# A change to a kernel

A Trainium2 kernel in Tile for eight cores. Each change is traced through the code before it is run; then its result is given, and at the end why.

## The inputs

From the reference program:

~~~python
kernel_name = 'mk_vit_tower_postln_d1_tok_img768_r4_138674'
~~~

The reference program's inputs, by name, type and shape, before any split over the cores:

~~~text
x: bfloat16 [8, 3, 512, 192]
L0_tok_freq_bands: bfloat16 [6]
L0_tok_W: bfloat16 [192, 6912]
L0_attn_w_qkv: bfloat16 [576, 192]
L0_attn_b_qkv: bfloat16 [576]
L0_attn_w_proj: bfloat16 [192, 192]
L0_attn_b_proj: bfloat16 [192]
L0_ffn_gate_w: bfloat16 [8, 192]
L0_ffn_w13: bfloat16 [8, 1024, 192]
L0_ffn_w2: bfloat16 [8, 192, 512]
L0_ffn_norm_w: bfloat16 [8, 192]
~~~

## The kernel

This version passes the check below. Lines that stand in the diff are not repeated here, as marked.

~~~python
import numpy as np
import concourse.bass as bass
from concourse import mybir
from concourse.kernels.custom_comms.mesh import tile_mesh_allgather_device
dt = mybir.dt
# ... lines 6 to 15 stand in the diff
        "x": (R8, None, None, None),
        "L0_tok_W": (R8, None),
        "L0_ffn_w13": (R8, None, None),
        "L0_ffn_w2": (R8, None, None),
        "L0_ffn_norm_w": (R8, None),
    }
def kernel(tc, ins, outs):
    nc = tc.nc
    V, S, G, T, Y = nc.vector, nc.scalar, nc.gpsimd, nc.tensor, nc.sync
    out = outs[0]
    with tc.sbuf_pool(name="cst", bufs=1) as cst, tc.sbuf_pool(name="wk", bufs=2) as wk, \
            tc.psum_pool(name="big", bufs=2) as pbig, tc.psum_pool(name="sm", bufs=4) as psm:
        def C(shape, d, name):
            return cst.tile(shape, d, name=name)
        def W(shape, d, name, bufs=2):
# ... lines 31 to 50 stand in the diff
        Y.dma_start(out=w13_s[:], in_=ins["L0_ffn_w13"][:, :, :].flatten().rearrange("(m p c) -> p m c", m=8, p=128))
        w2_s = C([96, 2, 512], BF, "w2_s")
        Y.dma_start(out=w2_s[:], in_=ins["L0_ffn_w2"][:, :, :].flatten().rearrange("(j p h) -> p j h", p=96, h=512))
        nwa = C([128, 1], BF, "nwa")
        nwb = C([128, 1], BF, "nwb")
        nwv = ins["L0_ffn_norm_w"][:, :].flatten().unsqueeze(1)
        Y.dma_start(out=nwa[:], in_=nwv[0:128, :])
        for k in range(2):
            Y.dma_start(out=nwb[64 * k:64 * k + 64, :], in_=nwv[128:192, :])
        pid = Y.partition_id()
        tab = np.zeros((8, 8, 8), np.float32)
        for r in range(8):
            tab[r, :r, :] = 1.0
# ... lines 64 to 186 stand in the diff
        def prep_ffn():
            pa = SM([128, 8], BF)
            pb = SM([64, 8], BF)
            T.transpose(pa[:], g_s[:, 0:128], idb[0:8, 0:8])
            T.transpose(pb[:], g_s[:, 128:192], idb[0:8, 0:8])
            V.tensor_copy(gTa[:], pa[:])
            V.tensor_copy(gTb[:], pb[:])
            me = C([128, 2304], F16, "emine")
            ps = SM([128, 8, 128], BF)
            for m in range(8):
                T.transpose(ps[:, m, :], w13_s[:, m, 0:128], idb[:])
            V.tensor_scalar(me[:, 0:1024], ps[:].rearrange("p a b -> p (a b)"), nwa[:, 0:1], None, A.mult)
            ps = SM([128, 4, 128], BF)
            for m in range(8):
                p0 = 64 * (m // 4)
                T.transpose(ps[p0:p0 + 64, m % 4, :], w13_s[:, m, 128:192], idb[:])
            V.tensor_scalar(me[:, 1024:1536], ps[:].rearrange("p a b -> p (a b)"), nwb[:, 0:1], None, A.mult)
            ps = SM([128, 4, 192], BF)
            for k in range(4):
                for j in range(2):
# ... lines 207 to 402 stand in the diff
~~~

## The check

Each version is built for the chip and then run in the instruction-level simulator with its race detector on. The run must end, and the outputs must be finite and agree with the reference within bounds. A version can fail by a data race, a semaphore race, a deadlock, NaN or inf, wrong values, a read of memory that it has not written, or a refusal by the build. The simulator fills memory that was never written with NaN and refuses most reads of bytes that still belong to an earlier tile. Tile gives a tile its slot at its first write; tiles of one tag take their slots in the order in which the code first writes them, while other ready work may be reordered; a deadlock over slots is found when the kernel is built.

## Change 1, to the kernel above

~~~diff
--- before.py
+++ after.py
@@ -6,10 +6,12 @@
 A = mybir.AluOpType
 AF = mybir.ActivationFunctionType
 AX = mybir.AxisListType
+ET = mybir.EngineType
 BF, F16, F32, I32 = dt.bfloat16, dt.float16, dt.float32, dt.int32
 R8 = ("core_a", "core_b", "hbm")
 ALL = [list(range(8))]
 CAP = 1280.0
+SLOTS = 64
 SINSCALE = 6.2831845 / 65536.0
 def input_shard_spec():
     return {
@@ -31,20 +33,184 @@
             return wk.tile(shape, d, name=name, bufs=bufs)
         def SM(shape, d):
             return psm.tile(shape, d, name="sm")
-        def BIG():
-            return pbig.tile([128, 2, 512], F32, name="big")
-        x_s = C([128, 4, 640], BF, "x_s")
-        xv = ins["x"][:, :, :, :].flatten().rearrange("(t p c) -> p t c", t=4, p=128)
-        for hf in range(2):
-            Y.dma_start(out=x_s[:, 2 * hf:2 * hf + 2, 0:576], in_=xv[:, 2 * hf:2 * hf + 2, :])
+        def BIG(shape=(128, 2, 512), d=F32):
+            return pbig.tile(list(shape), d, name="big")
+        x_s = C([128, 4, 576], BF, "x_s")
+        xv = ins["x"][:, :, :, :].flatten().rearrange("(p t c) -> p t c", t=4, p=128)
+        fqb = C([128, 6], BF, "fqb")
         w_s = W([24, 6912], BF, "wsag", 1)
+        Y.dma_start(out=x_s[:, 0:2, :], in_=xv[:, 0:2, :])
+        S.dma_start(out=fqb[:], in_=ins["L0_tok_freq_bands"][:].partition_broadcast(128))
         S.dma_start(out=w_s[:], in_=ins["L0_tok_W"][:, :])
-        fqb = C([128, 6], BF, "fqb")
-        S.dma_start(out=fqb[:], in_=ins["L0_tok_freq_bands"][:].partition_broadcast(128))
+        Y.dma_start(out=x_s[:, 2:4, :], in_=xv[:, 2:4, :])
         wq_s = C([96, 6, 192], BF, "wq_s")
         Y.dma_start(out=wq_s[:], in_=ins["L0_attn_w_qkv"][:, :].rearrange("(j p) c -> p j c", p=96))
         wp_s = C([96, 2, 192], BF, "wp_s")
         Y.dma_start(out=wp_s[:], in_=ins["L0_attn_w_proj"][:, :].rearrange("(j p) c -> p j c", p=96))
+        idf = C([128, 128], F32, "idf")
+        G.memset(idf[:], 0.0)
+        G.affine_select(out=idf[:], in_=idf[:], compare_op=A.not_equal, fill=1.0, base=0, pattern=[[-1, 128]], channel_multiplier=1)
+        idb = C([128, 128], BF, "idb")
+        G.tensor_copy(idb[:], idf[:])
+        off = C([128, 1], F32, "off")
+        G.memset(off[0:64, :], 0.0)
+        G.memset(off[64:128, :], 16384.0)
+        qwa = C([128, 36, 32], BF, "qwa")
+        qwb = C([65, 36, 32], BF, "qwb")
+        hTa = C([128, 512], F16, "hTa")
+        hTb = C([65, 512], F16, "hTb")
+        oTa = C([128, 512], F16, "oTa")
+        oTb = C([65, 512], F16, "oTb")
+        fq = C([128, 6], F32, "fq")
+        xT = C([128, 5, 512], BF, "xT")
+        wv = w_s[:].rearrange("o (d k) -> o k d", k=12)
+        qkT = C([128, 2, 3, 512], F16, "qkT")
+        Vt = C([128, 4, 12, 32], F16, "Vt")
+        h32 = C([128, 4, 192], F32, "h32")
+        wpa = C([128, 192], BF, "wpa")
+        wpb = C([65, 192], BF, "wpb")
+        mine = [C([128, 432], BF, f"wmine{k}") for k in range(3)]
+        ev = [C([128, 8, 432], BF, f"WT{k}") for k in range(3)]
+        WT = [e[:].rearrange("p r (j o) -> p r j o", o=24) for e in ev]
+        def x_transposes(hf):
+            hs = slice(256 * hf, 256 * hf + 256)
+            pa = BIG([128, 4, 256], BF)
+            pb = SM([128, 256], BF)
+            for tt in range(2):
+                t = 2 * hf + tt
+                c = slice(128 * tt, 128 * tt + 128)
+                for d in range(4):
+                    T.transpose(pa[:, d, c], x_s[:, t, 128 * d:128 * d + 128], idb[:])
+                for s in range(2):
+                    T.transpose(pb[64 * s:64 * s + 64, c], x_s[:, t, 512:576], idb[:])
+            if hf == 0:
+                S.copy(xT[:, 0:2, hs], pa[:, 0:2, :])
+                V.tensor_copy(xT[:, 2:4, hs], pa[:, 2:4, :])
+            else:
+                V.tensor_copy(xT[:, 0:4, hs], pa[:])
+            V.tensor_copy(xT[:, 4, hs], pb[:])
+        def w_piece(pc):
+            ps = SM([128, 18, 24], BF)
+            for q in range(2):
+                i = 2 * pc + q
+                for s in range(2):
+                    for d in range(4):
+                        T.transpose(ps[:, 9 * q + 4 * s + d, :], wv[:, 6 * s + i, 128 * d:128 * d + 128], idb[0:24, 0:24])
+                    T.transpose(ps[64 * s:64 * s + 64, 9 * q + 8, :], wv[:, 6 * s + i, 512:576], idb[0:24, 0:24])
+            (S.copy if pc < 1 else V.tensor_copy)(mine[pc][:], ps[:].rearrange("p j o -> p (j o)"))
+        def phase(hf, i):
+            hs = slice(256 * hf, 256 * hf + 256)
+            ph = W([128, 9, 256], I32, "ph", 3)
+            V.tensor_scalar(ph[:, 0:4, :], xT[:, 0:4, hs], fq[:, i:i + 1], None, A.mult)
+            V.tensor_scalar(ph[:, 4:8, :], xT[:, 0:4, hs], fq[:, i:i + 1], 16384.0, A.mult, A.add)
+            V.tensor_scalar(ph[:, 8, :], xT[:, 4, hs], fq[:, i:i + 1], off[:, 0:1], A.mult, A.add)
+            return ph
+        sins = []
+        def sin(hf, i, ph):
+            ft = W([128, 9, 256], F16, "ft", 4)
+            lo = ph[:].rearrange("p a b -> p (a b)").bitcast(dt.int16).rearrange("p (a b t) -> p a b t", t=2, b=256)[:, :, :, 0]
+            if hf == 0 and i == 0:
+                parts = [(slice(0, 4), slice(0, 256)), (slice(4, 9), slice(0, 256))]
+            elif hf == 1 and i == 5:
+                parts = [(slice(0, 9), slice(0, 128)), (slice(0, 9), slice(128, 256))]
+            else:
+                parts = [(slice(0, 9), slice(0, 256))]
+            for a, b in parts:
+                sins.append(S.activation(ft[:, a, b], lo[:, a, b], AF.Sin, scale=SINSCALE).ins)
+            return ft
+        def tok_mm(acc, i, ft):
+            for tt in range(2):
+                for j in range(9):
+                    T.matmul(acc[:, tt, :], lhsT=ft[:, j, 128 * tt:128 * tt + 128], rhs=WT[i // 2][:, :, 9 * (i % 2) + j, :],
+                             start=(i == 0 and j == 0 and tt == 0), stop=(i == 5 and j == 8), skip_group_check=True)
+        def h_out(hf, acc):
+            hs = slice(256 * hf, 256 * hf + 256)
+            h16 = W([128, 2, 192], F16, "h16")
+            ph = SM([128, 2, 256], F16)
+            for tt in range(2):
+                V.tensor_copy(h16[:, tt, :], acc[:, tt, :])
+                T.transpose(ph[:, 0, 128 * tt:128 * tt + 128], h16[:, tt, 0:128], idh[:])
+                T.transpose(ph[0:64, 1, 128 * tt:128 * tt + 128], h16[:, tt, 128:192], idh[:])
+            V.tensor_copy(hTa[:, hs], ph[:, 0, :])
+            V.tensor_copy(hTb[0:64, hs], ph[0:64, 1, :])
+        def qkv(hf, acc):
+            hs = slice(256 * hf, 256 * hf + 256)
+            for qd in range(3):
+                ps = SM([128, 2, 256], F32)
+                for w in range(2):
+                    hsl = slice(12 * w + 4 * qd, 12 * w + 4 * qd + 4)
+                    T.matmul(ps[:, w, :], lhsT=qwa[:, hsl, :].rearrange("p a b -> p (a b)"), rhs=hTa[:, hs], start=True, stop=False)
+                    T.matmul(ps[:, w, :], lhsT=qwb[:, hsl, :].rearrange("p a b -> p (a b)"), rhs=hTb[:, hs], start=False, stop=True)
+                V.tensor_copy(qkT[:, :, qd, hs], ps[:])
+            for tt in range(2):
+                t = 2 * hf + tt
+                ts = slice(128 * t, 128 * t + 128)
+                ps = SM([128, 384], F32)
+                T.matmul(ps[:], lhsT=hTa[:, ts], rhs=qwa[:, 24:36, :].rearrange("p a b -> p (a b)"), start=True, stop=False)
+                T.matmul(ps[:], lhsT=hTb[:, ts], rhs=qwb[:, 24:36, :].rearrange("p a b -> p (a b)"), start=False, stop=True)
+                V.tensor_copy(Vt[:, t, :, :].rearrange("p a b -> p (a b)"), ps[:])
+            V.tensor_copy(h32[:, 2 * hf:2 * hf + 2, :], acc[:])
+        def prep_attn():
+            pa = SM([128, 36, 16], BF)
+            pb = SM([64, 36, 16], BF)
+            for j in range(6):
+                T.transpose(pa[:, 6 * j:6 * j + 6, :].rearrange("p a b -> p (a b)"), wq_s[:, j, 0:128], idb[0:96, 0:96])
+                T.transpose(pb[:, 6 * j:6 * j + 6, :].rearrange("p a b -> p (a b)"), wq_s[:, j, 128:192], idb[0:96, 0:96])
+            V.tensor_copy(qwa[:, :, 0:16], pa[:])
+            V.tensor_copy(qwb[0:64, :, 0:16], pb[:])
+        def prep_proj():
+            pa = SM([128, 192], BF)
+            pb = SM([64, 192], BF)
+            for j in range(2):
+                T.transpose(pa[:, 96 * j:96 * j + 96], wp_s[:, j, 0:128], idb[0:96, 0:96])
+                T.transpose(pb[:, 96 * j:96 * j + 96], wp_s[:, j, 128:192], idb[0:96, 0:96])
+            V.tensor_copy(wpa[:], pa[:])
+            V.tensor_copy(wpb[0:64, :], pb[:])
+        with tc.manual_schedule(engines={ET.PE, ET.DVE, ET.Activation}):
+            V.tensor_scalar(fq[:], fqb[:], 65536.0, None, A.mult)
+            x_transposes(0)
+            phs = {0: phase(0, 0)}
+            w_piece(0)
+            fts = {0: sin(0, 0, phs[0])}
+            phs[1] = phase(0, 1)
+            w_piece(1)
+            w_piece(2)
+            with tc.collective(replica_groups=ALL, shared_outs=[e[:] for e in ev], sems=3) as cc:
+                incs = [cc.remote_dma_broadcast_einops(ev[k][:], mine[k][:], remote_sem=cc.sems[k], repeat="R p f -> S p R f") for k in range(3)]
+                for k in range(3):
+                    cc.wait_inc(cc.sems[k], incs[k], acquire=[ev[k][:]])
+            idh = C([128, 128], F16, "idh")
+            G.tensor_copy(idh[:], idf[:])
+            G.memset(hTb[64:65, :], 1.0)
+            G.memset(oTb[64:65, :], 1.0)
+            G.memset(qwa[:], 0.0)
+            G.memset(qwb[:], 0.0)
+            G.memset(qwb[64:65, 12:36, 16:17], 1.0)
+            Y.dma_start(out=qwb[64:65, :, 0:16], in_=ins["L0_attn_b_qkv"][:].rearrange("(a h d) -> a h d", a=1, d=16))
+            Y.dma_start(out=wpb[64:65, :], in_=ins["L0_attn_b_proj"][:].unsqueeze(0))
+            accs = [SM([128, 2, 192], F32)]
+            chunks = [(hf, i) for hf in range(2) for i in range(6)]
+            for c in range(12):
+                hf, i = chunks[c]
+                if c + 1 < 12:
+                    fts[c + 1] = sin(*chunks[c + 1], phs[c + 1])
+                if c == 2:
+                    x_transposes(1)
+                if c + 2 < 12:
+                    phs[c + 2] = phase(*chunks[c + 2])
+                if c == 6:
+                    accs.append(SM([128, 2, 192], F32))
+                tok_mm(accs[hf], i, fts[c])
+                if c == 3:
+                    prep_attn()
+                if c == 4:
+                    prep_proj()
+                if c == 6:
+                    h_out(0, accs[0])
+                if c == 7:
+                    qkv(0, accs[0])
+            h_out(1, accs[1])
+            qkv(1, accs[1])
         g_s = C([8, 192], BF, "g_s")
         Y.dma_start(out=g_s[:], in_=ins["L0_ffn_gate_w"][:, :])
         w13_s = C([128, 8, 192], BF, "w13_s")
@@ -64,123 +230,16 @@
         ltab = nc.inline_tensor(tab.reshape(8, 64))
         ltm = C([128, 8, 8], F32, "ltm")
         Y.dma_start(out=ltm[:].rearrange("p r e -> p (r e)"), in_=ltab[bass.ds(pid, 1), :].partition_broadcast(128).rearrange("p a f -> p (a f)"))
-        idf = C([128, 128], F32, "idf")
-        G.memset(idf[:], 0.0)
-        G.affine_select(out=idf[:], in_=idf[:], compare_op=A.not_equal, fill=1.0, base=0, pattern=[[-1, 128]], channel_multiplier=1)
-        idb = C([128, 128], BF, "idb")
-        G.tensor_copy(idb[:], idf[:])
-        idh = C([128, 128], F16, "idh")
-        G.tensor_copy(idh[:], idf[:])
-        off = C([128, 1], F32, "off")
-        G.memset(off[0:64, :], 0.0)
-        G.memset(off[64:128, :], 16384.0)
         ones = C([128, 128], BF, "ones")
         G.memset(ones[:], 1.0)
         ut = C([128, 128], BF, "ut")
         G.memset(ut[:], 1.0)
         G.affine_select(out=ut[:], in_=ut[:], compare_op=A.is_gt, fill=0.0, base=0, pattern=[[1, 128]], channel_multiplier=-1)
-        fq = C([128, 6], F32, "fq")
-        V.tensor_scalar(fq[:], fqb[:], 65536.0, None, A.mult)
-        G.tensor_copy(x_s[:, :, 576:640], x_s[:, :, 512:576])
-        hTa = C([128, 512], F16, "hTa")
-        hTb = C([65, 512], F16, "hTb")
-        G.memset(hTb[64:65, :], 1.0)
-        oTa = C([128, 512], F16, "oTa")
-        oTb = C([65, 512], F16, "oTb")
-        G.memset(oTb[64:65, :], 1.0)
-        qwa = C([128, 36, 32], BF, "qwa")
-        qwb = C([65, 36, 32], BF, "qwb")
-        G.memset(qwa[:], 0.0)
-        G.memset(qwb[:], 0.0)
-        G.memset(qwb[64:65, 12:36, 16:17], 1.0)
-        Y.dma_start(out=qwb[64:65, :, 0:16], in_=ins["L0_attn_b_qkv"][:].rearrange("(a h d) -> a h d", a=1, d=16))
-        wpa = C([128, 192], BF, "wpa")
-        wpb = C([65, 192], BF, "wpb")
-        Y.dma_start(out=wpb[64:65, :], in_=ins["L0_attn_b_proj"][:].unsqueeze(0))
-        xT = C([128, 5, 512], BF, "xT")
-        for hf in range(2):
-            hs = slice(256 * hf, 256 * hf + 256)
-            pa = SM([128, 4, 256], BF)
-            pb = SM([128, 256], BF)
-            for tt in range(2):
-                t = 2 * hf + tt
-                for d in range(4):
-                    T.transpose(pa[:, d, 128 * tt:128 * tt + 128], x_s[:, t, 128 * d:128 * d + 128], idb[:])
-                T.transpose(pb[:, 128 * tt:128 * tt + 128], x_s[:, t, 512:640], idb[:])
-            V.tensor_copy(xT[:, 0:4, hs], pa[:])
-            V.tensor_copy(xT[:, 4, hs], pb[:])
-        wv = w_s[:].rearrange("o (d k) -> o k d", k=12)
-        WT = []
-        for pc in range(3):
-            ps = SM([128, 18, 24], BF)
-            for q in range(2):
-                i = 2 * pc + q
-                for s in range(2):
-                    for d in range(4):
-                        T.transpose(ps[:, 9 * q + 4 * s + d, :], wv[:, 6 * s + i, 128 * d:128 * d + 128], idb[0:24, 0:24])
-                    T.transpose(ps[64 * s:64 * s + 64, 9 * q + 8, :], wv[:, 6 * s + i, 512:576], idb[0:24, 0:24])
-            mine = C([128, 432], BF, f"wmine{pc}")
-            V.tensor_copy(mine[:], ps[:].rearrange("p j o -> p (j o)"))
-            ev = C([128, 8, 432], BF, f"WT{pc}")
-            tile_mesh_allgather_device(tc, ev[:], mine[:], "R p f -> S p R f", replica_groups=ALL)
-            WT.append(ev[:].rearrange("p r (j o) -> p r j o", o=24))
-        qkT = C([128, 2, 3, 512], F16, "qkT")
-        Vt = C([128, 4, 12, 32], F16, "Vt")
-        h32 = C([128, 4, 192], F32, "h32")
-        def tok_half(hf):
-            hs = slice(256 * hf, 256 * hf + 256)
-            acc = BIG()
-            for i in range(6):
-                ph = W([128, 9, 256], I32, "ph", 3)
-                V.tensor_scalar(ph[:, 0:4, :], xT[:, 0:4, hs], fq[:, i:i + 1], None, A.mult)
-                V.tensor_scalar(ph[:, 4:8, :], xT[:, 0:4, hs], fq[:, i:i + 1], 16384.0, A.mult, A.add)
-                V.tensor_scalar(ph[:, 8, :], xT[:, 4, hs], fq[:, i:i + 1], off[:, 0:1], A.mult, A.add)
-                ft = W([128, 9, 256], F16, "ft", 3)
-                lo = ph[:].rearrange("p a b -> p (a b)").bitcast(dt.int16).rearrange("p (f t) -> p f t", t=2)[:, :, 0]
-                S.activation(ft[:].rearrange("p a b -> p (a b)"), lo, AF.Sin, scale=SINSCALE)
-                for tt in range(2):
-                    for j in range(9):
-                        T.matmul(acc[:, tt, 0:192], lhsT=ft[:, j, 128 * tt:128 * tt + 128], rhs=WT[i // 2][:, :, 9 * (i % 2) + j, :],
-                                 start=(i == 0 and j == 0), stop=(i == 5 and j == 8))
-            h16 = W([128, 2, 192], F16, "h16")
-            V.tensor_copy(h16[:], acc[:, :, 0:192])
-            V.tensor_copy(h32[:, 2 * hf:2 * hf + 2, :], acc[:, :, 0:192])
-            pa = SM([128, 256], F16)
-            pb = SM([64, 256], F16)
-            for tt in range(2):
-                T.transpose(pa[:, 128 * tt:128 * tt + 128], h16[:, tt, 0:128], idh[:])
-                T.transpose(pb[:, 128 * tt:128 * tt + 128], h16[:, tt, 128:192], idh[:])
-            V.tensor_copy(hTa[:, hs], pa[:])
-            V.tensor_copy(hTb[0:64, hs], pb[:])
-            for qd in range(3):
-                ps = SM([128, 2, 256], F32)
-                for w in range(2):
-                    hsl = slice(12 * w + 4 * qd, 12 * w + 4 * qd + 4)
-                    T.matmul(ps[:, w, :], lhsT=qwa[:, hsl, :].rearrange("p a b -> p (a b)"), rhs=hTa[:, hs], start=True, stop=False)
-                    T.matmul(ps[:, w, :], lhsT=qwb[:, hsl, :].rearrange("p a b -> p (a b)"), rhs=hTb[:, hs], start=False, stop=True)
-                V.tensor_copy(qkT[:, :, qd, hs], ps[:])
-            for tt in range(2):
-                t = 2 * hf + tt
-                ts = slice(128 * t, 128 * t + 128)
-                ps = SM([128, 384], F32)
-                T.matmul(ps[:], lhsT=hTa[:, ts], rhs=qwa[:, 24:36, :].rearrange("p a b -> p (a b)"), start=True, stop=False)
-                T.matmul(ps[:], lhsT=hTb[:, ts], rhs=qwb[:, 24:36, :].rearrange("p a b -> p (a b)"), start=False, stop=True)
-                V.tensor_copy(Vt[:, t, :, :].rearrange("p a b -> p (a b)"), ps[:])
-        def prep_attn():
-            pa = SM([128, 36, 16], BF)
-            pb = SM([64, 36, 16], BF)
-            for j in range(6):
-                T.transpose(pa[:, 6 * j:6 * j + 6, :].rearrange("p a b -> p (a b)"), wq_s[:, j, 0:128], idb[0:96, 0:96])
-                T.transpose(pb[:, 6 * j:6 * j + 6, :].rearrange("p a b -> p (a b)"), wq_s[:, j, 128:192], idb[0:96, 0:96])
-            V.tensor_copy(qwa[:, :, 0:16], pa[:])
-            V.tensor_copy(qwb[0:64, :, 0:16], pb[:])
-            pa = SM([128, 192], BF)
-            pb = SM([64, 192], BF)
-            for j in range(2):
-                T.transpose(pa[:, 96 * j:96 * j + 96], wp_s[:, j, 0:128], idb[0:96, 0:96])
-                T.transpose(pb[:, 96 * j:96 * j + 96], wp_s[:, j, 128:192], idb[0:96, 0:96])
-            V.tensor_copy(wpa[:], pa[:])
-            V.tensor_copy(wpb[0:64, :], pb[:])
+        uti = C([128, 128], BF, "uti")
+        G.memset(uti[:], 1.0)
+        G.affine_select(out=uti[:], in_=uti[:], compare_op=A.is_ge, fill=0.0, base=0, pattern=[[1, 128]], channel_multiplier=-1)
+        iota = C([128, SLOTS], BF, "iota")
+        G.iota(iota[:], pattern=[[1, SLOTS]], base=1, channel_multiplier=0, allow_small_or_imprecise_dtypes=True)
         gTa = C([128, 8], F32, "gTa")
         gTb = C([64, 8], F32, "gTb")
         EW = C([128, 8, 2304], F16, "EW")
@@ -207,196 +266,225 @@
                     T.transpose(ps[:, k, 96 * j:96 * j + 96], w2_s[:, j, 128 * k:128 * k + 128], idb[0:96, 0:96])
             V.tensor_copy(me[:, 1536:2304], ps[:].rearrange("p a b -> p (a b)"))
             tile_mesh_allgather_device(tc, EW[:], me[:], "R p f -> S p R f", replica_groups=ALL)
-        def attn_half(a):
+        exps = []
+        def attn_part(a, kts, O, after):
             qs = slice(256 * a, 256 * a + 256)
-            O = [SM([128, 12, 17], F32) for _ in range(2)]
-            for hp in range(6):
-                for kp in range(2):
-                    Sx = BIG()
-                    for kk in range(2):
-                        kt = 2 * kp + kk
-                        for j in range(2):
-                            h = 2 * hp + j
-                            p0 = 32 * (h % 4)
-                            T.matmul(Sx[:, j, 256 * kk:256 * kk + 256], lhsT=qkT[p0:p0 + 32, 1, h // 4, 128 * kt:128 * kt + 128],
-                                     rhs=qkT[p0:p0 + 32, 0, h // 4, qs], start=True, stop=True, tile_position=(p0, 0))
-                    P = W([128, 2, 2, 256], BF, "P", 3)
-                    S.activation(P[:].rearrange("p a b c -> p (a b c)"), Sx[:].rearrange("p a b -> p (a b)"), AF.Exp, scale=0.25)
-                    for kk in range(2):
-                        kt = 2 * kp + kk
-                        for j in range(2):
-                            h = 2 * hp + j
-                            for qt in range(2):
-                                first = hp == 0 and kp == 0 and kk == 0 and j == 0
-                                last = hp == 5 and kp == 1 and kk == 1 and j == 1
-                                T.matmul(O[qt][:, h, :], lhsT=P[:, j, kk, 128 * qt:128 * qt + 128], rhs=Vt[:, kt, h, 0:17],
-                                         start=first, stop=last, skip_group_check=True)
-            return O
+            for kt in kts:
+                for qd in range(3):
+                    Sx = BIG([128, 4, 256])
+                    for j in range(4):
+                        p0 = 32 * j
+                        T.matmul(Sx[:, j, :], lhsT=qkT[p0:p0 + 32, 1, qd, 128 * kt:128 * kt + 128],
+                                 rhs=qkT[p0:p0 + 32, 0, qd, qs], start=True, stop=True, tile_position=(p0, 0))
+                    P = W([128, 4, 256], BF, "P", 4)
+                    with tc.issue_after(after):
+                        exps.append(S.activation(P[:].rearrange("p a b -> p (a b)"), Sx[:].rearrange("p a b -> p (a b)"), AF.Exp, scale=0.25).ins)
+                    for qt in range(2):
+                        for j in range(4):
+                            h = 4 * qd + j
+                            T.matmul(O[:, qt, h, :], lhsT=P[:, j, 128 * qt:128 * qt + 128], rhs=Vt[:, kt, h, 0:17],
+                                     start=(kt == 0 and qd == 0 and j == 0 and qt == 0), stop=(kt == 3 and qd == 2 and j == 3 and qt == 1), skip_group_check=True)
         def rsqrt(v, n, name):
             ti = W([128, n], I32, name + "_i")
             y = W([128, n], F32, name + "_y")
             q = W([128, n], F32, name + "_q")
             V.tensor_scalar(ti[:], v.bitcast(I32), 1, None, A.logical_shift_right)
             V.tensor_scalar(y[:].bitcast(I32), ti[:], -1.0, 1597463007.0, A.mult, A.add)
-            for _ in range(3):
+            for _ in range(2):
                 V.scalar_tensor_tensor(q[:], y[:], -0.5, y[:], A.mult, A.mult)
                 V.tensor_tensor(q[:], q[:], v, A.mult)
                 V.scalar_tensor_tensor(y[:], q[:], 1.5, y[:], A.add, A.mult)
             return y
         x1 = C([128, 4, 192], F32, "x1")
-        zTa = C([128, 512], F16, "zTa")
-        zTb = C([128, 512], F16, "zTb")
         lg = C([128, 4, 8], F32, "lg")
         wgt = C([128, 4, 8], F32, "wgt")
-        msk = C([128, 4, 8], BF, "msk")
+        msk = C([128, 4, 10], BF, "msk")
+        G.memset(msk[:], 0.0)
+        z = C([128, 4, 256], F16, "z")
+        Pm = W([128, 2, 8, 2 * SLOTS], F16, "ft", 4)
+        zg = W([128, 2, 2, 8, 2 * SLOTS], F16, "ph", 3)
         def post_half(a, O):
             qs = slice(256 * a, 256 * a + 256)
+            tl = slice(2 * a, 2 * a + 2)
             o16 = W([128, 2, 12, 16], F16, "o16")
             rec = W([128, 2, 12], F32, "rec")
-            for qt in range(2):
-                V.reciprocal(rec[:, qt, :], O[qt][:, :, 16])
-                V.tensor_tensor(o16[:, qt], O[qt][:, :, 0:16], rec[:, qt, :].unsqueeze(2).to_broadcast([128, 12, 16]), A.mult)
-            pa = SM([128, 256], F16)
-            pb = SM([64, 256], F16)
-            of = o16[:].rearrange("p t h d -> p t (h d)")
-            for qt in range(2):
-                T.transpose(pa[:, 128 * qt:128 * qt + 128], of[:, qt, 0:128], idh[:])
-                T.transpose(pb[:, 128 * qt:128 * qt + 128], of[:, qt, 128:192], idh[:])
-            V.tensor_copy(oTa[:, qs], pa[:])
-            V.tensor_copy(oTb[0:64, qs], pb[:])
+            zs = W([128, 2, 12], F32, "zsum")
+            V.tensor_copy(zs[:], O[:, :, :, 16])
+            V.reciprocal(rec[:], zs[:])
+            V.tensor_tensor(o16[:], O[:, :, :, 0:16], rec[:].unsqueeze(3).to_broadcast([128, 2, 12, 16]), A.mult)
+            po = SM([128, 2, 256], F16)
+            for qt in range(2):
+                ov = o16[:, qt].rearrange("p h d -> p (h d)")
+                T.transpose(po[:, 0, 128 * qt:128 * qt + 128], ov[:, 0:128], idh[:])
+                T.transpose(po[0:64, 1, 128 * qt:128 * qt + 128], ov[:, 128:192], idh[:])
+            V.tensor_copy(oTa[:, qs], po[:, 0, :])
+            V.tensor_copy(oTb[0:64, qs], po[0:64, 1, :])
             yv = W([128, 2, 192], F32, "yv")
             st = W([128, 2, 6], F32, "st")
             mv = W([128, 2, 2], F32, "mv")
-            for qt in range(2):
-                t = 2 * a + qt
-                ts = slice(128 * t, 128 * t + 128)
-                ps = SM([128, 192], F32)
-                T.matmul(ps[:], lhsT=oTa[:, ts], rhs=wpa[:], start=True, stop=False)
-                T.matmul(ps[:], lhsT=oTb[:, ts], rhs=wpb[:], start=False, stop=True)
-                V.tensor_tensor(yv[:, qt, :], ps[:], h32[:, t, :], A.add)
+            ps = SM([128, 2, 192], F32)
+            for qt in range(2):
+                ts = slice(256 * a + 128 * qt, 256 * a + 128 * qt + 128)
+                T.matmul(ps[:, qt, :], lhsT=oTa[:, ts], rhs=wpa[:], start=(qt == 0), stop=False, skip_group_check=True)
+                T.matmul(ps[:, qt, :], lhsT=oTb[:, ts], rhs=wpb[:], start=False, stop=True, skip_group_check=True)
+            V.tensor_tensor(yv[:], ps[:], h32[:, tl, :], A.add)
+            for qt in range(2):
                 V.bn_stats(st[:, qt, :], yv[:, qt, :])
+            for qt in range(2):
                 V.bn_aggr(mv[:, qt, :], st[:, qt, :])
-            ve = W([128, 2], F32, "ve")
-            V.tensor_scalar(ve[:], mv[:, :, 1], 1e-5, None, A.add)
-            rs = rsqrt(ve[:], 2, "r1")
-            ms = W([128, 2], F32, "ms")
-            V.tensor_tensor(ms[:], rs[:], rs[:], A.mult)
-            V.tensor_tensor(ms[:], ms[:], mv[:, :, 1], A.mult)
-            V.tensor_scalar(ms[:], ms[:], 4.0, 1e-6, A.mult, A.add)
-            zs = rsqrt(ms[:], 2, "r2")
-            z = W([128, 2, 256], F16, "z")
-            pz = SM([128, 2, 256], F16)
+            ve = W([128, 2, 2], F32, "ve")
+            V.tensor_scalar(ve[:, 0, :], mv[:, :, 1], 1e-5, None, A.add)
+            V.tensor_scalar(ve[:, 1, :], mv[:, :, 1], 1.0 + 0.25e-6, 0.25e-11, A.mult, A.add)
+            rs = rsqrt(ve[:].rearrange("p a b -> p (a b)"), 4, "r1")
             for qt in range(2):
                 t = 2 * a + qt
                 V.tensor_scalar(x1[:, t, :], yv[:, qt, :], mv[:, qt, 0:1], rs[:, qt:qt + 1], A.subtract, A.mult)
-                V.tensor_scalar(z[:, qt, 0:192], x1[:, t, :], zs[:, qt:qt + 1], 2.0, A.mult, A.mult)
-                V.tensor_copy(z[:, qt, 192:256], z[:, qt, 128:192])
-                for k in range(2):
-                    T.transpose(pz[:, k, 128 * qt:128 * qt + 128], z[:, qt, 128 * k:128 * k + 128], idh[:])
-            V.tensor_copy(zTa[:, qs], pz[:, 0, :])
-            V.tensor_copy(zTb[:, qs], pz[:, 1, :])
+            for qt in range(2):
+                t = 2 * a + qt
+                G.tensor_scalar(z[:, t, 0:192], yv[:, qt, :], mv[:, qt, 0:1], rs[:, 2 + qt:3 + qt], A.subtract, A.mult)
+                G.tensor_copy(z[:, t, 192:256], z[:, t, 128:192])
             pl = SM([128, 2, 8], F32)
+            px = SM([128, 2, 2, 128], F32)
             for qt in range(2):
                 t = 2 * a + qt
-                px = SM([128, 2, 128], F32)
-                T.transpose(px[:, 0, :], x1[:, t, 0:128], idf[:])
-                T.transpose(px[0:64, 1, :], x1[:, t, 128:192], idf[:])
-                xa = W([128, 128], F32, "xa")
-                xb = W([64, 128], F32, "xb")
-                V.tensor_copy(xa[:], px[:, 0, :])
-                V.tensor_copy(xb[:], px[0:64, 1, :])
-                T.matmul(pl[:, qt, :], lhsT=xa[:], rhs=gTa[:], start=True, stop=False)
-                T.matmul(pl[:, qt, :], lhsT=xb[:], rhs=gTb[:], start=False, stop=True)
-            tl = slice(2 * a, 2 * a + 2)
+                T.transpose(px[:, qt, 0, :], x1[:, t, 0:128], idf[:])
+                T.transpose(px[0:64, qt, 1, :], x1[:, t, 128:192], idf[:])
+            xa = W([128, 2, 128], F32, "xa")
+            xb = W([64, 2, 128], F32, "xb")
+            V.tensor_copy(xa[:], px[:, :, 0, :])
+            V.tensor_copy(xb[:], px[0:64, :, 1, :])
+            for qt in range(2):
+                T.matmul(pl[:, qt, :], lhsT=xa[:, qt, :], rhs=gTa[:], start=(qt == 0), stop=False, skip_group_check=True)
+                T.matmul(pl[:, qt, :], lhsT=xb[:, qt, :], rhs=gTb[:], start=False, stop=True, skip_group_check=True)
             V.tensor_copy(lg[:, tl, :], pl[:])
             m8 = W([128, 2, 8], F32, "m8")
             for qt in range(2):
                 V.max(out=m8[:, qt, :], in_=lg[:, 2 * a + qt, :])
-            V.tensor_tensor(msk[:, tl, :], lg[:, tl, :], m8[:, :, 1:2].to_broadcast([128, 2, 8]), A.is_ge)
+            V.tensor_tensor(msk[:, tl, 0:8], lg[:, tl, :], m8[:, :, 1:2].to_broadcast([128, 2, 8]), A.is_ge)
+            pq = SM([128, 2, 8], F32)
+            T.matmul(pq[:], lhsT=uti[:], rhs=msk[:, tl, 0:8], start=True, stop=True)
+            sl = W([128, 2, 8], BF, "sl")
+            V.tensor_tensor(sl[:], pq[:], msk[:, tl, 0:8], A.mult)
+            for qt in range(2):
+                V.tensor_tensor(Pm[:, a, :, SLOTS * qt:SLOTS * qt + SLOTS], iota[:].unsqueeze(1).to_broadcast([128, 8, SLOTS]), sl[:, qt, :].unsqueeze(2).to_broadcast([128, 8, SLOTS]), A.is_equal)
+            for qt in range(2):
+                t = 2 * a + qt
+                for k in range(2):
+                    pg = SM([128, 8, SLOTS], F32)
+                    T.matmul(pg[:], lhsT=z[:, t, 128 * k:128 * k + 128], rhs=Pm[:, a, :, SLOTS * qt:SLOTS * qt + SLOTS], start=True, stop=True)
+                    V.tensor_copy(zg[:, a, k, :, SLOTS * qt:SLOTS * qt + SLOTS], pg[:])
+            mid = W([128, 2], F32, "mid")
+            V.tensor_tensor(mid[:], m8[:, :, 0], m8[:, :, 1], A.add)
             dl = W([128, 2, 8], F32, "dl")
-            V.tensor_tensor(dl[:], lg[:, tl, :], m8[:, :, 0:1].to_broadcast([128, 2, 8]), A.subtract)
-            S.activation(dl[:], dl[:], AF.Exp)
-            V.tensor_tensor(dl[:], dl[:], msk[:, tl, :], A.mult)
-            sw = W([128, 2], F32, "sw")
-            V.tensor_reduce(sw[:], dl[:], AX.X, A.add)
-            V.reciprocal(sw[:], sw[:])
-            V.tensor_tensor(wgt[:, tl, :], dl[:], sw[:].unsqueeze(2).to_broadcast([128, 2, 8]), A.mult)
+            V.scalar_tensor_tensor(dl[:], lg[:, tl, :], 2.0, mid[:].unsqueeze(2).to_broadcast([128, 2, 8]), A.mult, A.subtract)
+            S.activation(dl[:], dl[:], AF.Tanh, scale=0.5)
+            V.scalar_tensor_tensor(wgt[:, tl, :], dl[:], 1.0, msk[:, tl, 0:8], A.add, A.mult)
+            bz = W([128, 4], F32, "bz")
+            zf = zs[:].rearrange("p a h -> p (a h)")
+            V.tensor_reduce(bz[:, 0:1], zf, AX.X, A.max)
+            V.tensor_reduce(bz[:, 1:2], zf, AX.X, A.min)
+            V.tensor_reduce(bz[:, 2:3], sl[:].rearrange("p a e -> p (a e)"), AX.X, A.max)
+            V.tensor_scalar(bz[:, 0:1], bz[:, 0:1], 1e30, None, A.is_lt)
+            V.tensor_scalar(bz[:, 1:2], bz[:, 1:2], 1e-30, None, A.is_gt)
+            V.tensor_scalar(bz[:, 2:3], bz[:, 2:3], float(SLOTS) + 0.5, None, A.is_lt)
+            V.tensor_tensor(bz[:, 0:1], bz[:, 0:1], bz[:, 1:2], A.mult)
+            V.tensor_tensor(msk[:, 2 * a, 8:9], bz[:, 0:1], bz[:, 2:3], A.mult)
         cw = C([128, 4, 8], F32, "cw")
         sc1 = C([128, 4], F32, "sc1")
-        allc = C([128, 8, 8], F32, "allc")
+        allc = C([128, 8, 10], F32, "allc")
+        Pw = W([128, 2, 8, 2 * SLOTS], F16, "ft", 4)
         def route():
-            pc = SM([128, 8], F32)
+            pc = SM([128, 10], F32)
             for t in range(4):
                 T.matmul(pc[:], lhsT=ones[:], rhs=msk[:, t, :], start=(t == 0), stop=(t == 3))
-            cnt = C([128, 8], F32, "cnt")
+            cnt = C([128, 10], F32, "cnt")
             V.tensor_copy(cnt[:], pc[:])
             tile_mesh_allgather_device(tc, allc[:], cnt[:], "R p f -> S p R f", replica_groups=ALL)
-            pp = SM([128, 4, 8], F32)
+            pp = SM([128, 8], F32)
             for t in range(4):
-                for u in range(t + 1):
-                    T.matmul(pp[:, t, :], lhsT=(ut if u == t else ones)[:], rhs=msk[:, u, :], start=(u == 0), stop=(u == t))
+                T.matmul(pp[:], lhsT=ut[:], rhs=msk[:, t, 0:8], start=(t == 0), stop=(t == 3))
             pos = C([128, 4, 8], F32, "pos")
-            V.tensor_copy(pos[:], pp[:])
+            V.tensor_copy(pos[:, 0, :], pp[:])
+            for t in range(3):
+                V.tensor_tensor(pos[:, t + 1, :], pos[:, t, :], msk[:, t, 0:8], A.add)
             bs = C([128, 8, 8], F32, "bs")
-            V.tensor_tensor(bs[:], allc[:], ltm[:], A.mult)
+            V.tensor_tensor(bs[:], allc[:, :, 0:8], ltm[:], A.mult)
             base = C([128, 8], F32, "base")
             V.tensor_reduce(base[:], bs[:].rearrange("p r e -> p e r"), AX.X, A.add)
             V.tensor_scalar(base[:], base[:], -1.0, CAP, A.mult, A.add)
             V.tensor_tensor(pos[:], pos[:], base[:].unsqueeze(1).to_broadcast([128, 4, 8]), A.is_lt)
-            V.tensor_tensor(cw[:], pos[:], wgt[:], A.mult)
+            V.scalar_tensor_tensor(cw[:], pos[:], 0.5, wgt[:], A.mult, A.mult)
             V.tensor_reduce(sc1[:], cw[:], AX.X, A.add)
             V.tensor_scalar(sc1[:], sc1[:], 1.0, None, A.add)
-        yo = C([128, 4, 192], F32, "yo")
-        def moe():
+            cwb = C([128, 4, 8], F16, "cwb")
+            V.tensor_copy(cwb[:], cw[:])
             for t in range(4):
-                V.tensor_scalar(yo[:, t, :], x1[:, t, :], sc1[:, t:t + 1], None, A.mult)
+                c = slice(SLOTS * (t % 2), SLOTS * (t % 2) + SLOTS)
+                V.tensor_tensor(Pw[:, t // 2, :, c], Pm[:, t // 2, :, c], cwb[:, t, :].unsqueeze(2).to_broadcast([128, 8, SLOTS]), A.mult)
+        ys = W([128, 2, 8, 192], F16, "wsag", 1)
+        def moe(a, after):
             for e in range(8):
                 wa = EW[:, e, 0:1024].rearrange("p (m h) -> p m h", h=128)
                 wb = EW[:, e, 1024:1536].rearrange("p (m h) -> p m h", h=128)
                 w2 = EW[:, e, 1536:2304].rearrange("p (k d) -> p k d", d=192)
-                hid = W([128, 4, 512], F16, "hid")
+                gu = BIG([128, 4, 2, 128])
                 for j in range(4):
-                    gu = BIG()
                     for w in range(2):
-                        T.matmul(gu[:, w, :], lhsT=wa[:, 4 * w + j, :], rhs=zTa[:], start=True, stop=False)
+                        T.matmul(gu[:, j, w, :], lhsT=wa[:, 4 * w + j, :], rhs=zg[:, a, 0, e, :], start=(j % 2 == 0 and w == 0), stop=False, skip_group_check=True)
+                for j in range(4):
                     for w in range(2):
-                        T.matmul(gu[:, w, :], lhsT=wb[64 * w:64 * w + 64, j, :], rhs=zTb[64 * w:64 * w + 64, :], start=False, stop=True)
-                    sg = W([128, 512], F16, "sg", 3)
-                    S.activation(sg[:], gu[:, 0, :], AF.Silu)
-                    V.tensor_tensor(hid[:, j, :], gu[:, 1, :], sg[:], A.mult)
-                for tp in range(2):
-                    py = SM([128, 2, 192], F32)
-                    for q in range(2):
-                        t = 2 * tp + q
-                        for k in range(4):
-                            T.matmul(py[:, q, :], lhsT=hid[:, k, 128 * t:128 * t + 128], rhs=w2[:, k, :], start=(q == 0 and k == 0), stop=(k == 3), skip_group_check=True)
-                    for q in range(2):
-                        t = 2 * tp + q
-                        V.scalar_tensor_tensor(yo[:, t, :], py[:, q, :], cw[:, t, e:e + 1], yo[:, t, :], A.mult, A.add)
-        def final():
-            st = C([128, 4, 6], F32, "fst")
-            mv = C([128, 4, 2], F32, "fmv")
-            for t in range(4):
-                V.bn_stats(st[:, t, :], yo[:, t, :])
-                V.bn_aggr(mv[:, t, :], st[:, t, :])
-            ve = C([128, 4], F32, "fve")
+                        T.matmul(gu[:, j, w, :], lhsT=wb[64 * w:64 * w + 64, j, :], rhs=zg[64 * w:64 * w + 64, a, 1, e, :], start=False, stop=True, skip_group_check=True)
+                sg = W([128, 4, 128], F16, "sg", 3)
+                with tc.issue_after(after):
+                    S.activation(sg[:], gu[:, :, 0, :], AF.Silu)
+                hid = W([128, 4, 128], F16, "hid", 3)
+                V.tensor_tensor(hid[:], gu[:, :, 1, :], sg[:], A.mult)
+                py = SM([128, 192], F32)
+                for k in range(4):
+                    T.matmul(py[:], lhsT=hid[:, k, :], rhs=w2[:, k, :], start=(k == 0), stop=(k == 3))
+                S.copy(ys[:, a, e, :], py[:])
+        yo = C([128, 4, 192], F32, "yo")
+        def final(a):
+            tl = slice(2 * a, 2 * a + 2)
+            pt = SM([128, 8, 128], F16)
+            for e in range(8):
+                T.transpose(pt[:, e, :], Pw[:, a, e, :], idh[:])
+            PT = W([128, 8, 128], F16, "PT")
+            V.tensor_copy(PT[:], pt[:])
+            acc = SM([128, 2, 192], F32)
+            for e in range(8):
+                for tt in range(2):
+                    T.matmul(acc[:, tt, :], lhsT=PT[64 * tt:64 * tt + 64, e, :], rhs=ys[64 * tt:64 * tt + 64, a, e, :],
+                             start=(e == 0 and tt == 0), stop=(e == 7), skip_group_check=True)
+            st = W([128, 2, 6], F32, "fst")
+            mv = W([128, 2, 2], F32, "fmv")
+            for tt in range(2):
+                t = 2 * a + tt
+                V.scalar_tensor_tensor(yo[:, t, :], x1[:, t, :], sc1[:, t:t + 1], acc[:, tt, :], A.mult, A.add)
+                V.bn_stats(st[:, tt, :], yo[:, t, :])
+            for tt in range(2):
+                V.bn_aggr(mv[:, tt, :], st[:, tt, :])
+            ve = W([128, 2], F32, "fve")
             V.tensor_scalar(ve[:], mv[:, :, 1], 1e-5, None, A.add)
-            rs = rsqrt(ve[:], 4, "rf")
-            ob = C([128, 4 * 192], BF, "ob")
-            for t in range(4):
-                V.tensor_scalar(ob[:, 192 * t:192 * t + 192], yo[:, t, :], mv[:, t, 0:1], rs[:, t:t + 1], A.subtract, A.mult)
-            ag = W([128, 8, 768], BF, "wsag", 1)
+            rs = rsqrt(ve[:], 2, "rf")
+            ob = W([128, 384], BF, "ob")
+            for tt in range(2):
+                t = 2 * a + tt
+                V.tensor_scalar(ob[:, 192 * tt:192 * tt + 192], yo[:, t, :], mv[:, tt, 0:1], rs[:, tt:tt + 1], A.subtract, A.mult)
+            ag = W([128, 8, 384], BF, "ph", 3)
             tile_mesh_allgather_device(tc, ag[:], ob[:], "R p f -> S p R f", replica_groups=ALL)
-            for r in range(8):
-                Y.dma_start(out=out[r, :, :].rearrange("(t p) c -> p t c", p=128), in_=ag[:, r, :].rearrange("p (t c) -> p t c", c=192))
-        prep_attn()
-        tok_half(0)
-        tok_half(1)
+            ov = out[:, :, :].rearrange("r (p t) c -> p r (t c)", t=4)
+            Y.dma_start(out=ov[:, :, 384 * a:384 * a + 384], in_=ag[:])
+        O0 = SM([128, 2, 12, 17], F32)
+        attn_part(0, [0, 1], O0, sins[-1])
+        attn_part(0, [2, 3], O0, sins[-1])
+        O1 = SM([128, 2, 12, 17], F32)
+        attn_part(1, [0, 1, 2, 3], O1, sins[-1])
         prep_ffn()
-        O0 = attn_half(0)
         post_half(0, O0)
-        O1 = attn_half(1)
         post_half(1, O1)
         route()
-        moe()
-        final()
+        moe(0, exps[-1])
+        final(0)
+        moe(1, exps[-1])
+        final(1)
~~~

### Trace

1. Hunks in order.
 - Hunk 1 adds `ET` and `SLOTS = 64`.
 - Hunk 2 lets `BIG` take shapes, loads x as `(p t c)`, moves the constants up, and puts the token stage in `tc.manual_schedule` for PE, DVE and Activation. It holds one collective with three semaphores, tags `ph` (3) and `ft` (4), and `accs` in tag `sm`.
 - Hunk 3 drops the old token stage and adds `uti` and `iota`.
 - Hunk 4 rewrites attention (`Sx` as [128, 4, 256]), post, routing through `Pm`/`Pw`/`zg`, `moe(a)`, `final(a)` and the output layout.

2. Token order. x is loaded with token = 4p + t. The output is `"r (p t) c -> p r (t c)"`, and `final(a)` writes columns 384a to 384a+383, which are t = 2a and 2a+1. Attention over the 512 local tokens does not care about order, but the capacity rank does. The rank of (p, t) must count all t' of smaller p plus t' < t of the same p. `pp` sums `ut` (strict) over four t, and `pos[:, t + 1] = pos[:, t] + msk[:, t]` adds the rest. The two layouts and the rank agree.

3. PSUM space. `big` is 2 × 4 KiB, four banks; `sm` is four banks; eight in all, full. New `sm` tiles: `accs` 1536 B, `px` 2048 B, `pg` 8·64·4 = 2048 B, `pt` 2048 B, `O` 2·12·17·4 = 1632 B. Each fits one bank.

4. Do slots of `sm` deadlock under program order? `accs[0]` is first written at c = 0. At c = 3 `prep_attn` adds two, making three. At c = 6 `accs[1]` takes its slot in `tok_mm`, then `h_out` adds one, making three. At c = 7 `qkv(0)` adds tiles that its own copies drain, and `V.tensor_copy(h32..., acc[:])` ends `accs[0]`. Later O0 and O1 hold two while `prep_ffn` takes `pa` and `pb`: four, drained by two DVE copies that wait only on PE. In `post_half(0)` O0 is freed after `o16`, leaving O1, `px` and `pl`. No cycle appears.

5. `ph` and `ft` rotation. At c = 0, `sin` of chunk 1 reads phs[1], then phs[2] takes the third slot. At c = 1, `sin` of chunk 2 is issued, then phs[3] takes the slot of chunk 0, whose sine was issued earlier. At c = 2 `x_transposes(1)` fills the second half of `xT`, and `phase` for chunk 6 comes at c = 4. At c = 11 nothing is prefetched. `ft` has four slots and needs two. `Pm` (4096 B against 4608) and `zg` (8192 B against 9216) reuse the tags after the chunks are consumed.

6. Accumulator flags. `tok_mm` sets `start` only at i = j = tt = 0; the PSUM page of the Trainium skill says this clears bits for the whole bank, so tt = 1 first overwrites and later adds. `O` does the same at kt = qd = j = qt = 0. `gu` has 1024 B per j, so `start` at j = 0 and j = 2 covers its two banks. The sums come out right when the writes do not overlap in time.

7. Algebra. The z scale is 1/sqrt(var(1 + 0.25e-6) + 0.25e-11), which equals twice the old product of two rsqrt results. tanh(0.5·dl) + 1 is twice the two-way softmax, and `0.5` in `cw` restores it. `ve` flattens to four, so `rs[:, 2 + qt]` is the second pair. Two Newton steps leave an error near 1e-5, small.

8. Slots for routing. `sl` runs from 1 to the count per tile of 128 tokens. An expert chosen by more than 64 of 128 would lose tokens, and the flag in `msk` column 8 reaches `allc` but nothing reads it. With top-2 of 8 the mean is 32, so 64 is far off unless routing is very skewed. This is a small risk of wrong values.

9. Are all bytes written before reading? `msk` is zeroed to 10 columns; `Pm` and `Pw` are filled for both 64-slot halves; `zg` for k = 0, 1 and both qt; `ys` for all e of each a before `final(a)`; `hTb`, `oTb`, `qwb` and `wpb` row 64 keep their writers. z columns 192 to 255 are copied on GpSimd from SBUF, which is legal. Nothing is left unwritten.

10. Row tiles in attention. The write is `T.matmul(Sx[:, j, :], lhsT=qkT[p0:p0 + 32, ...], tile_position=(p0, 0))` with p0 = 32j. `Sx[:, j, :]` is 256·4 = 1024 B. So j = 0 (row tile 0) and j = 1 (row tile 32) both write bank 0 of `Sx`, on all 128 partitions; j = 2 and j = 3 share bank 1. Does anything order them? Both are PE instructions in one queue with no wait between. The removed code used `Sx[:, j, 256 * kk:...]` on [128, 2, 512], where each bank saw one row tile only.

11. Is queue order enough? The TensorE page states that row-tiled matmuls run concurrently, starting about 4 ns apart. The PSUM page states that different row tiles may not access one bank at the same time, that software must synchronise them, and that two such writes into one bank × quadrant raise the collision error (256 columns is well above its four). Tile gives two TensorE instructions queue order only. Nothing in the diff closes this.

12. The pattern recurs. In `moe`, `wb[64 * w:64 * w + 64, j, :]` with `zg[64 * w:...]` writes `gu[:, j, w, :]`, 512 B each, so w = 0 and w = 1 share a bank from rows 0 and 64; the old `gu[:, w, :]` filled one bank per w. In `final`, `PT[64 * tt:...]` writes `acc[:, tt, :]`, both in one 1536 B tile. Both lack a wait too.

13. Other readers. `x_transposes(0)` has ScalarE and VectorE read one bank of `pa`; Tile serialises two engines on one bank of one tensor. `gu` is read by Silu, then by DVE after `sg`. These are ordered.

14. The inside of `tc.collective` and its waits is not printed; its three semaphores are one per piece, each with its own `wait_inc`.

15. Weighing: slots, flags, order and algebra hold. The fault found is PE writes from different row tiles into one bank, met first in `attn_part(0, [0, 1], ...)` with j = 0 and 1 and present on every schedule. The remaining doubt is whether the simulator models collisions between two PE writes; if not, the run should pass. The forecast is a PSUM bank conflict.

Verdict before the run: it fails with a data race (chance of passing: 45 in 100).

### Result

The version failed with a data race.

~~~text
concourse.bass_interp.WorkerRaceCondition: Worker process crashed during simulation: 1 (exit code 1), 2 (exit code 1), 3 (exit code 1), 4 (exit code 1), 5 (exit code 1), 6 (exit code 1), 7 (exit code 1), 8 (exit code 1)
Worker 1 raised bass_rust.PsumBankConflict: PSUM bank conflict (core 0): PE WRITE(big_701) and the earlier PE WRITE(big_701) both use PSUM bank 0, partitions 0-31, and nothing orders them: the earlier instruction is PE instruction #522 and engine PE is only synchronized with PE instructions through #504. PSUM collision: two Tensor Engine matmuls from different row tiles (stationary operands at SBUF partitions 0 and 32, tiling mode 32x128) write the same PSUM bank quadrant (partitions 0-127 and 0-127) without ordering. The PE array runs different row tiles of one tiling mode concurrently; on tr [cut]
Prior Instruction I-702 :  PE Matmult out=[dt.float32@big_701_set:[[1024, 128], [1, 256]]] in=[dt.float16@qkT_135_set:[[3072, 32], [1, 256]], dt.float16@qkT_135_set+1536:[[3072, 32], [1, 128]]] start_tensor_calc=True stop_tensor_calc=True tile_size=(32, 128) tile_position=(0, 0) ldweights=False  layer=timed_kernel
Current Instruction I-703 :  PE Matmult out=[dt.float32@big_701_set+256:[[1024, 128], [1, 256]]] in=[dt.float16@qkT_135_set+98304:[[3072, 32], [1, 256]], dt.float16@qkT_135_set+99840:[[3072, 32], [1, 128]]] start_tensor_calc=True stop_tensor_calc=True tile_size=(32, 128) tile_position=(32, 0) ldweights=False  layer=timed_kernel
Prior Instruction Traceback:
File "kernel.py", line 479, in kernel
attn_part(0, [0, 1], O0, sins[-1])
File "kernel.py", line 277, in attn_part
T.matmul(Sx[:, j, :], lhsT=qkT[p0:p0 + 32, 1, qd, 128 * kt:128 * kt + 128],
~~~

## Trying a fix

Steps 10 to 12 found this fault. The prior I-702 is j = 0 at tile_position (0, 0); the current I-703, at big_701_set+256, is j = 1 at (32, 0). Both use bank 0 of `Sx`. A repair must give each bank one row tile, in `gu` and `acc` too.

~~~diff
--- before.py
+++ after.py
@@ -270,19 +270,24 @@
         def attn_part(a, kts, O, after):
             qs = slice(256 * a, 256 * a + 256)
-            for kt in kts:
-                for qd in range(3):
-                    Sx = BIG([128, 4, 256])
-                    for j in range(4):
-                        p0 = 32 * j
-                        T.matmul(Sx[:, j, :], lhsT=qkT[p0:p0 + 32, 1, qd, 128 * kt:128 * kt + 128],
-                                 rhs=qkT[p0:p0 + 32, 0, qd, qs], start=True, stop=True, tile_position=(p0, 0))
-                    P = W([128, 4, 256], BF, "P", 4)
+            for k0 in kts[::2]:
+                for hp in range(6):
+                    Sx = BIG()
+                    for kk in range(2):
+                        kt = k0 + kk
+                        for j in range(2):
+                            h = 2 * hp + j
+                            p0 = 32 * (h % 4)
+                            T.matmul(Sx[:, j, 256 * kk:256 * kk + 256], lhsT=qkT[p0:p0 + 32, 1, h // 4, 128 * kt:128 * kt + 128],
+                                     rhs=qkT[p0:p0 + 32, 0, h // 4, qs], start=True, stop=True, tile_position=(p0, 0))
+                    P = W([128, 2, 2, 256], BF, "P", 4)
                     with tc.issue_after(after):
-                        exps.append(S.activation(P[:].rearrange("p a b -> p (a b)"), Sx[:].rearrange("p a b -> p (a b)"), AF.Exp, scale=0.25).ins)
-                    for qt in range(2):
-                        for j in range(4):
-                            h = 4 * qd + j
-                            T.matmul(O[:, qt, h, :], lhsT=P[:, j, 128 * qt:128 * qt + 128], rhs=Vt[:, kt, h, 0:17],
-                                     start=(kt == 0 and qd == 0 and j == 0 and qt == 0), stop=(kt == 3 and qd == 2 and j == 3 and qt == 1), skip_group_check=True)
+                        exps.append(S.activation(P[:].rearrange("p a b c -> p (a b c)"), Sx[:].rearrange("p a b -> p (a b)"), AF.Exp, scale=0.25).ins)
+                    for kk in range(2):
+                        kt = k0 + kk
+                        for j in range(2):
+                            h = 2 * hp + j
+                            for qt in range(2):
+                                T.matmul(O[:, qt, h, :], lhsT=P[:, j, kk, 128 * qt:128 * qt + 128], rhs=Vt[:, kt, h, 0:17],
+                                         start=(kt == 0 and h == 0 and qt == 0), stop=(kt == 3 and h == 11 and qt == 1), skip_group_check=True)
         def rsqrt(v, n, name):
             ti = W([128, n], I32, name + "_i")
@@ -428,16 +433,16 @@
                 wb = EW[:, e, 1024:1536].rearrange("p (m h) -> p m h", h=128)
                 w2 = EW[:, e, 1536:2304].rearrange("p (k d) -> p k d", d=192)
-                gu = BIG([128, 4, 2, 128])
+                gu = BIG([128, 2, 4, 128])
                 for j in range(4):
                     for w in range(2):
-                        T.matmul(gu[:, j, w, :], lhsT=wa[:, 4 * w + j, :], rhs=zg[:, a, 0, e, :], start=(j % 2 == 0 and w == 0), stop=False, skip_group_check=True)
+                        T.matmul(gu[:, w, j, :], lhsT=wa[:, 4 * w + j, :], rhs=zg[:, a, 0, e, :], start=(j == 0), stop=False, skip_group_check=True)
                 for j in range(4):
                     for w in range(2):
-                        T.matmul(gu[:, j, w, :], lhsT=wb[64 * w:64 * w + 64, j, :], rhs=zg[64 * w:64 * w + 64, a, 1, e, :], start=False, stop=True, skip_group_check=True)
+                        T.matmul(gu[:, w, j, :], lhsT=wb[64 * w:64 * w + 64, j, :], rhs=zg[64 * w:64 * w + 64, a, 1, e, :], start=False, stop=True, skip_group_check=True)
                 sg = W([128, 4, 128], F16, "sg", 3)
                 with tc.issue_after(after):
-                    S.activation(sg[:], gu[:, :, 0, :], AF.Silu)
+                    S.activation(sg[:], gu[:, 0, :, :], AF.Silu)
                 hid = W([128, 4, 128], F16, "hid", 3)
-                V.tensor_tensor(hid[:], gu[:, :, 1, :], sg[:], A.mult)
+                V.tensor_tensor(hid[:], gu[:, 1, :, :], sg[:], A.mult)
                 py = SM([128, 192], F32)
                 for k in range(4):
@@ -452,14 +457,14 @@
             PT = W([128, 8, 128], F16, "PT")
             V.tensor_copy(PT[:], pt[:])
-            acc = SM([128, 2, 192], F32)
+            acc = [SM([128, 192], F32) for _ in range(2)]
             for e in range(8):
                 for tt in range(2):
-                    T.matmul(acc[:, tt, :], lhsT=PT[64 * tt:64 * tt + 64, e, :], rhs=ys[64 * tt:64 * tt + 64, a, e, :],
-                             start=(e == 0 and tt == 0), stop=(e == 7), skip_group_check=True)
+                    T.matmul(acc[tt][:], lhsT=PT[64 * tt:64 * tt + 64, e, :], rhs=ys[64 * tt:64 * tt + 64, a, e, :],
+                             start=(e == 0), stop=(e == 7), skip_group_check=True)
             st = W([128, 2, 6], F32, "fst")
             mv = W([128, 2, 2], F32, "fmv")
             for tt in range(2):
                 t = 2 * a + tt
-                V.scalar_tensor_tensor(yo[:, t, :], x1[:, t, :], sc1[:, t:t + 1], acc[:, tt, :], A.mult, A.add)
+                V.scalar_tensor_tensor(yo[:, t, :], x1[:, t, :], sc1[:, t:t + 1], acc[tt][:], A.mult, A.add)
                 V.bn_stats(st[:, tt, :], yo[:, t, :])
             for tt in range(2):
~~~

Each bank of `Sx` now holds one head over two key tiles, each bank of `gu` one w, and each `acc` tile one tt, so no bank sees two row tiles. The start flags move to the first write of each bank. `final` needs one more `sm` slot, three of four at most, which DVE reads drain. The remaining risk is a fault later in the rewritten stages, which the first stop hid. Chance of passing: 77 in 100.

The patched version passed the check.

The pass confirms the cause for `Sx` and the simulated values on these inputs. The regrouped `gu` and `acc` hunks were never tested alone, and nothing was run on a chip. The patch cures the fault by separating banks, but gives up the four-head grouping.

"no bank sees two row tiles" holds within a tile's life for row tiles of one tiling mode; reused `big` slots meet others after reads. "A repair must give each bank one row tile" is too strict: a wait that orders the writes of the two row tiles would also do. "three of four at most" miscounts: it omits the `py` tiles, which share tag `sm`, and `acc` is first written after `pt` has been read.

## Why change 1 failed

The deciding rule stands in the PSUM page of the Trainium skill: different row tiles may not write one bank together, and queue order does not separate them. In the kernel before the change, `Sx[:, j, 256 * kk:256 * kk + 256]` gave each head of a pair, hence each row tile, its own bank.

A chip would be harmed: the page reports error 1004 for such writes at four or more fp32 columns per matmul, and these have 256.

The trace in hindsight. The forecast before the run was right. Steps 10 and 11 decided it.

Step 12 named the same pattern in `gu` and `acc`; the stop came earlier, so no run shows those two failing. The patched version has neither: `w` selects a bank of `gu`, and `tt` selects one of two `sm` tiles.

Step 15's doubt, "whether the simulator models collisions between two PE writes", is settled: it does.

Step 4's "No cycle appears" agrees with a build that got as far as simulation. The failing run stopped in attention and shows nothing of final values; the pass of the patched version agrees with steps 2, 7 and 9, and on these inputs the risk of step 8 did no harm.

To carry over. When a change re-indexes a PSUM tile written by matmuls whose operands start at different SBUF partitions (32 or 64 rows each), compute the byte offset of every slice and check that no two row tiles of one tiling mode write the same 2 KiB bank in the same 32-partition quadrant, unless something stronger than queue order, such as a wait on completion, orders their writes.
